# A change to a kernel

A Trainium2 kernel in Tile for eight cores. Each change is traced through the code before it is run; then its result is given, and at the end why.

## The inputs

From the reference program:

~~~python
kernel_name = 'mk_seq_postln_d1_jaxref_r8_63142f'
~~~

The reference program's inputs, by name, type and shape, before any split over the cores:

~~~text
L0_attn_x: bfloat16 [16, 512, 128]
L0_attn_Wq: bfloat16 [128, 128]
L0_attn_bq: bfloat16 [128]
L0_attn_Wk: bfloat16 [128, 128]
L0_attn_bk: bfloat16 [128]
L0_attn_Wv: bfloat16 [128, 128]
L0_attn_bv: bfloat16 [128]
L0_attn_Wo: bfloat16 [128, 128]
L0_attn_bo: bfloat16 [128]
L0_ffn_Wg: bfloat16 [128, 8]
L0_ffn_We: bfloat16 [8, 128, 128]
L0_ffn_be: bfloat16 [8, 128]
~~~

## The kernel

This version passes the check below.

~~~python
import numpy as np
import ml_dtypes
from contextlib import ExitStack
import concourse.bass as bass
from concourse import mybir
BF = mybir.dt.bfloat16
F32 = mybir.dt.float32
AF = mybir.ActivationFunctionType
OP = mybir.AluOpType
AX = mybir.AxisListType
ET = mybir.EngineType
bf16 = ml_dtypes.bfloat16
def input_shard_spec():
    return {"L0_attn_x": (("core_a", "core_b", "hbm"), None, None)}
def _consts():
    c = {}
    I = np.eye(128, dtype=np.float32)
    R = np.zeros((128, 128), np.float32)
    for h in range(16):
        for d in range(8):
            if d < 4:
                R[h * 8 + d + 4, h * 8 + d] = -1.0
            else:
                R[h * 8 + d - 4, h * 8 + d] = 1.0
    C = I - 1.0 / 128
    row0 = np.zeros((128, 128), np.float32)
    row0[0] = 1.0
    c["mats"] = np.concatenate([I, R], 1).astype(bf16)
    c["mats2"] = np.concatenate([C, np.zeros((128, 8)), np.full((128, 1), 1 / 128, np.float32), row0], 1).astype(bf16)
    theta = 1250.0 ** (-2.0 * np.arange(4) / 8)
    pos = np.arange(1, 513)
    ang = theta[:, None].astype(np.float32) * pos[None, :].astype(np.float32)
    cos = np.tile(np.cos(ang), (32, 1))
    sin = np.tile(np.sin(ang), (32, 1))
    s = 1 / np.sqrt(8.0)
    cs = np.stack([cos * s, sin * s, cos, sin], 1).astype(bf16)
    c["cs"] = np.stack([cs[:, :, :256], cs[:, :, 256:]], 0)
    km = np.zeros((128, 16), np.float32)
    for p in range(128):
        km[p, p // 8] = 1
    c["km"] = km
    return c
def kernel(tc, ins, outs):
    nc = tc.nc
    K = _consts()
    x, out = ins["L0_attn_x"], outs[0]
    d_mats = nc.inline_tensor(K["mats"], name="c_mats")
    d_mats2 = nc.inline_tensor(K["mats2"], name="c_mats2")
    d_cs = nc.inline_tensor(K["cs"], name="c_cs")
    d_km = nc.inline_tensor(K["km"], name="c_km")
    W = {k: ins["L0_attn_" + k] for k in ("Wq", "Wk", "Wv", "Wo", "bq", "bk", "bv", "bo")}
    with ExitStack() as es:
        cp = es.enter_context(tc.sbuf_pool(name="const", bufs=1))
        wk = es.enter_context(tc.sbuf_pool(name="work", bufs=2))
        sm = es.enter_context(tc.sbuf_pool(name="small", bufs=2))
        pp = es.enter_context(tc.sbuf_pool(name="ptiles", bufs=22))
        U = [(0, 0, (0, 1)), (0, 1, (0, 1)), (1, 0, (0, 1)), (1, 1, (0,)), (1, 1, (1,))]
        ps_s = es.enter_context(tc.psum_pool(name="ps_s", bufs=2))
        ps_o = es.enter_context(tc.psum_pool(name="ps_o", bufs=1))
        ps_m = es.enter_context(tc.psum_pool(name="ps_m", bufs=3))
        mats = cp.tile([128, 256], BF, name="mats")
        ident, rotm = mats[:, 0:128], mats[:, 128:256]
        M = cp.tile([128, 265], BF, name="M")
        cen, row0 = M[:, 0:128], M[:, 137:265]
        xs = [cp.tile([128, 2, 128], BF, name=f"xs{u}") for u in range(4)]
        w_sb = {k: cp.tile([128, 128], BF, name="w" + k) for k in ("Wq", "Wk", "Wv", "Wo")}
        cs = [cp.tile([128, 4, 256], BF, name=f"cs{i}") for i in range(2)]
        km = cp.tile([128, 16], F32, name="km")
        we = cp.tile([128, 8, 128], BF, name="we")
        bcol = {k: cp.tile([128, 1], BF, name="c" + k) for k in ("bq", "bk", "bv", "bo")}
        beS = cp.tile([128, 2, 128], BF, name="beS")
        def ldx(eng, u):
            eng.dma_start(out=xs[u][:], in_=x[u // 2, (u % 2) * 256:(u % 2) * 256 + 256].rearrange("(t p) d -> p t d", p=128))
        def ldb(eng, k):
            eng.dma_start(out=bcol[k][:], in_=W[k].rearrange("(p o) -> p o", o=1))
        nc.sync.dma_start(out=mats[:], in_=d_mats[:, :])
        nc.scalar.dma_start(out=w_sb["Wq"][:], in_=W["Wq"][:, :])
        ldx(nc.sync, 0)
        nc.scalar.dma_start(out=w_sb["Wk"][:], in_=W["Wk"][:, :])
        ldb(nc.sync, "bq")
        ldb(nc.scalar, "bk")
        nc.scalar.preload_act_table_set("natural_log_exp_and_others")
        nc.sync.dma_start(out=cs[0][:], in_=d_cs[0])
        nc.sync.dma_start(out=km[:], in_=d_km[:, :])
        nc.sync.dma_start(out=w_sb["Wv"][:], in_=W["Wv"][:, :])
        ldx(nc.sync, 1)
        nc.sync.dma_start(out=cs[1][:], in_=d_cs[1])
        ldx(nc.sync, 2)
        ldx(nc.sync, 3)
        nc.sync.dma_start(out=M[:], in_=d_mats2[:, :])
        nc.sync.dma_start(out=M[:, 128:136], in_=ins["L0_ffn_Wg"][:, :])
        nc.sync.dma_start(out=w_sb["Wo"][:], in_=W["Wo"][:, :])
        ldb(nc.sync, "bv")
        ldb(nc.sync, "bo")
        va = [cp.tile([128, 2, 16, 9], BF, name=f"va{u}") for u in range(4)]
        kM = [cp.tile([128, 16, 256], BF, name=f"kM{u}") for u in range(4)]
        onesm = cp.tile([128, 512], BF, name="onesm")
        nc.vector.memset(onesm[:], 1.0)
        nc.gpsimd.memset(va[0][:], 1.0)
        nc.gpsimd.memzero(kM[2][:])
        nc.gpsimd.memset(va[2][:], 1.0)
        nc.gpsimd.memset(va[1][:], 1.0)
        nc.gpsimd.memzero(kM[1][:])
        nc.gpsimd.memset(va[3][:], 1.0)
        nc.gpsimd.memzero(kM[3][:])
        nc.gpsimd.dma_start(out=we[:], in_=ins["L0_ffn_We"].rearrange("e d h -> d e h"))
        nc.gpsimd.memzero(beS[:])
        for i in range(2):
            nc.gpsimd.dma_start(out=beS[8 * i:8 * i + 8, i, :], in_=ins["L0_ffn_be"][:, :])
        epsc = cp.tile([128, 2], F32, name="epsc")
        nc.vector.memset(epsc[:, 0:1], 1e-5)
        nc.vector.memset(epsc[:, 1:2], 1e-10)
        dpad = [cp.tile([128, 128], BF, name=f"dpad{i}") for i in range(2)]
        for t in dpad:
            nc.gpsimd.memzero(t[:])
        brow = cp.tile([128, 138], BF, name="brow")
        nc.gpsimd.memzero(brow[:])
        wqT = cp.tile([128, 256], BF, name="wqT")
        wkT = cp.tile([128, 256], BF, name="wkT")
        wvT = cp.tile([128, 128], BF, name="wvT")
        woM = cp.tile([128, 138], BF, name="woM")
        brot = cp.tile([128, 2], F32, name="brot")
        bres = cp.tile([128, 1], F32, name="bres")
        csg = cp.tile([128, 8], F32, name="csg")
        xT = [cp.tile([128, 256], BF, name=f"xT{u}") for u in range(4)]
        qT = [cp.tile([128, 256], BF, name=f"qT{u}") for u in range(4)]
        oT = [cp.tile([128, 128 * len(u[2])], BF, name=f"oT{i}") for i, u in enumerate(U)]
        res = [cp.tile([128, len(u[2]), 128], BF, name=f"res{i}") for i, u in enumerate(U)]
        every = [cp.tile([128, 8, 128 * len(u[2])], BF, name=f"every{i}") for i, u in enumerate(U)]
        def mt(shape, dt=F32, nm="m"):
            return ps_m.tile(shape, dt, name=nm, tag="m")
        def wprep(k, dst, n, act):
            p = mt([128, 512])
            nc.tensor.matmul(p[:, :n], w_sb[k][:], mats[:, :n], start=True, stop=True)
            if act:
                nc.scalar.copy(dst[:], p[:, :n])
            else:
                nc.vector.tensor_copy(out=dst[:], in_=p[:, :n])
        def prep_late():
            p = mt([128, 512])
            nc.tensor.matmul(p[:, :137], w_sb["Wo"][:], M[:, :137], start=True, stop=True)
            nc.tensor.matmul(p[:, 256:264], onesm[:, :128], M[:, 128:136], start=True, stop=True)
            nc.vector.tensor_copy(out=woM[:, :137], in_=p[:, :137])
            nc.vector.tensor_copy(out=csg[:], in_=p[:, 256:264])
            yield
            yield
            p = mt([128, 512])
            nc.tensor.matmul(p[:1, :137], bcol["bo"][:], M[:, :137], start=True, stop=False)
            nc.tensor.matmul(p[:1, :137], bcol["bv"][:], woM[:, :137], start=False, stop=True)
            nc.vector.tensor_copy(out=brow[:1, :137], in_=p[:1, :137])
            p = mt([128, 512])
            nc.tensor.matmul(p[:, :1], cen, bcol["bo"][:], start=True, stop=False)
            nc.tensor.matmul(p[:, :1], woM[:, 0:128], bcol["bv"][:], start=False, stop=True)
            nc.vector.tensor_copy(out=bres[:], in_=p[:, :1])
            yield
        def xpose(w, act=False):
            p = mt([128, 2, 128], BF, "mt")
            for i in range(2):
                nc.tensor.transpose(p[:, i], xs[w][:, i], ident)
            nc.vector.tensor_copy(out=xT[w][:], in_=p[:].rearrange("a b c -> a (b c)"))
        def rope_mm(w, src):
            p = mt([128, 2, 256])
            for r in range(2):
                nc.tensor.matmul(p[:, r], src[:, r * 128:(r + 1) * 128], xT[w][:], start=True, stop=True)
            return p
        def rope_dve(w, p, dst, bk, bi, ci):
            t = wk.tile([128, 2, 256], BF, name="ropet")
            for r in range(2):
                bias = bcol[bk][:] if r == 0 else brot[:, bi:bi + 1]
                nc.vector.scalar_tensor_tensor(t[:, r], p[:, r], bias, cs[w % 2][:, ci + r], op0=OP.add, op1=OP.mult)
            nc.vector.tensor_add(dst, t[:, 0], t[:, 1])
        def vproj(w):
            p = mt([128, 2, 128])
            for kb in range(2):
                nc.tensor.matmul(p[:, kb], xT[w][:, kb * 128:(kb + 1) * 128], wvT[:], start=True, stop=True)
            nc.vector.tensor_copy(out=va[w][:, :, :, 0:8], in_=p[:].rearrange("p k (h d) -> p k h d", d=8))
        def proj_q(w):
            xpose(w)
            yield
            rope_dve(w, rope_mm(w, wqT), qT[w][:], "bq", 0, 0)
            yield
        def proj_k(w):
            kk = wk.tile([128, 256], BF, name="kk")
            rope_dve(w, rope_mm(w, wkT), kk[:], "bk", 1, 2)
            for h in range(16):
                nc.sync.dma_start(out=kM[w][8 * h:8 * h + 8, h], in_=kk[8 * h:8 * h + 8, :])
            yield
            vproj(w)
            yield
        def ffn(u, tail=False):
            b, H, qts = U[u]
            nt = len(qts)
            w = b * 2 + H
            o0 = qts[0] * 128
            xTu, oTu = xT[w][:, o0:o0 + 128 * nt], oT[u][:]
            p = mt([128, 512])
            nc.tensor.matmul(p[:, :128 * nt], cen, xTu, start=True, stop=False)
            nc.tensor.matmul(p[:, :128 * nt], woM[:, 0:128], oTu, start=False, stop=True)
            rcT = wk.tile([128, 256], BF, name="rcT")
            nc.vector.tensor_scalar(rcT[:, :128 * nt], p[:, :128 * nt], bres[:], None, op0=OP.add)
            rcv = rcT[:, :128 * nt].rearrange("d (p i) -> d i p", i=nt)
            xv = xTu.rearrange("d (p i) -> d i p", i=nt)
            ov = oTu.rearrange("d (p i) -> d i p", i=nt)
            yield
            r = mt([128, nt, 256])
            for i in range(nt):
                nc.tensor.matmul(r[:, i, :137], row0, brow[:, :137], start=True, stop=False)
                nc.tensor.matmul(r[:, i, :137], xv[:, i], M[:, :137], start=False, stop=False)
                nc.tensor.matmul(r[:, i, :137], ov[:, i], woM[:, :137], start=False, stop=True)
            B = [128, nt, 8]
            lg = sm.tile([128, 2, 8], F32, name="lg")[:, :nt]
            mean = sm.tile([128, 2], F32, name="mean")[:, :nt]
            st = sm.tile([128, 2, 6], F32, name="st")[:, :nt]
            mv = sm.tile([128, 2, 2], F32, name="mv")[:, :nt]
            for i in range(nt):
                nc.vector.bn_stats(st[:, i], r[:, i, 0:128])
            nc.vector.tensor_copy(out=mean, in_=r[:, :, 136])
            for i in range(nt):
                nc.vector.bn_aggr(mv[:, i], st[:, i])
            nc.vector.tensor_tensor(lg, csg[:].unsqueeze(1).to_broadcast(B), mean.unsqueeze(2).to_broadcast(B), op=OP.mult)
            nc.vector.tensor_tensor(lg, r[:, :, 128:136], lg, op=OP.subtract)
            yield
            lnv = sm.tile([128, 2], F32, name="lnv")[:, :nt]
            rstd = sm.tile([128, 2], F32, name="rstd")[:, :nt]
            std = sm.tile([128, 2], F32, name="std")[:, :nt]
            nc.scalar.activation(lnv, mv[:, :, 1], AF.Ln, bias=epsc[:, 0:1])
            nc.scalar.activation(rstd, lnv, AF.Exp, scale=-0.5)
            nc.scalar.activation(std, lnv, AF.Exp, scale=0.5)
            top = sm.tile([128, 2, 8], F32, name="top")[:, :nt]
            for i in range(nt):
                nc.vector.max(top[:, i], lg[:, i])
            e = sm.tile([128, 2, 8], F32, name="e")[:, :nt]
            for i in range(nt):
                nc.vector.tensor_scalar(e[:, i], lg[:, i], top[:, i, 0:1], rstd[:, i:i + 1], op0=OP.subtract, op1=OP.mult)
            yield
            ee = sm.tile([128, 2, 8], F32, name="ee")[:, :nt]
            nc.scalar.activation(ee, e, AF.Exp)
            em = sm.tile([128, 2, 8], F32, name="em")[:, :nt]
            den = sm.tile([128, 2], F32, name="den")[:, :nt]
            for i in range(nt):
                nc.vector.scalar_tensor_tensor(em[:, i], lg[:, i], top[:, i, 1:2], ee[:, i], op0=OP.is_ge, op1=OP.mult)
            nc.vector.reduce_sum(den, em, axis=AX.X)
            rden = sm.tile([128, 2], F32, name="rden")[:, :nt]
            nc.vector.reciprocal(rden, den)
            disp = sm.tile([128, 2, 8], F32, name="disp")[:, :nt]
            nc.vector.tensor_tensor(disp, em, rden.unsqueeze(2).to_broadcast(B), op=OP.mult)
            dp = dpad[u % 2]
            nc.vector.tensor_tensor(dp[:, 0:8 * nt].rearrange("p (a b) -> p a b", b=8), disp, std.unsqueeze(2).to_broadcast(B), op=OP.mult)
            yield
            prod = wk.tile([128, 2, 8, 128], BF, name="prod")
            for i in range(nt):
                for eh in range(2):
                    p = mt([128, 4, 128])
                    nc.tensor.matmul(p[:], rcv[:, i], we[:, eh * 4:eh * 4 + 4], start=True, stop=True)
                    if tail and eh == 1:
                        for k in range(4):
                            nc.scalar.activation(prod[:, i, eh * 4 + k], p[:, k], AF.Copy, scale=disp[:, i, eh * 4 + k:eh * 4 + k + 1])
                    else:
                        nc.vector.tensor_tensor(prod[:, i, eh * 4:eh * 4 + 4], p[:],
                                                disp[:, i, eh * 4:eh * 4 + 4].unsqueeze(2).to_broadcast([128, 4, 128]), op=OP.mult)
                    if eh == 0 and i == nt - 1:
                        p = mt([128, 128], BF, "mt")
                        nc.tensor.transpose(p[:], dp[:], ident)
                        dT = sm.tile([128, 128], BF, name="dT")
                        nc.vector.tensor_copy(out=dT[:], in_=p[:])
                    yield
            acc = mt([128, nt, 128])
            for i in range(nt):
                nc.tensor.matmul(acc[:, i], rcv[:, i], ident, start=True, stop=False)
                nc.tensor.matmul(acc[:, i], dT[:], beS[:, i], start=False, stop=False)
                for ex in range(8):
                    nc.tensor.matmul(acc[:, i], ident, prod[:, i, ex], start=False, stop=(ex == 7))
                if i < nt - 1:
                    yield
            st2 = sm.tile([128, 2, 6], F32, name="st2")[:, :nt]
            mv2 = sm.tile([128, 2, 2], F32, name="mv2")[:, :nt]
            for i in range(nt):
                nc.vector.bn_stats(st2[:, i], acc[:, i])
            for i in range(nt):
                nc.vector.bn_aggr(mv2[:, i], st2[:, i])
            vv = sm.tile([128, 2], F32, name="vv")[:, :nt]
            nc.vector.scalar_tensor_tensor(vv, mv[:, :, 1], 1e-5, mv2[:, :, 1], op0=OP.mult, op1=OP.add)
            yield
            nc.scalar.activation(vv, vv, AF.Ln, bias=epsc[:, 1:2])
            rstd2 = sm.tile([128, 2], F32, name="rstd2")[:, :nt]
            nc.scalar.activation(rstd2, vv, AF.Exp, scale=-0.5)
            for i in range(nt):
                nc.vector.tensor_scalar(res[u][:, i], acc[:, i], mv2[:, i, 0:1], rstd2[:, i:i + 1], op0=OP.subtract, op1=OP.mult)
            with tc.collective(replica_groups=[list(range(8))], shared_outs=[every[u][:]], sems=1) as cc:
                (recv,) = cc.sems
                inc = cc.remote_dma_broadcast_einops(every[u][:], res[u][:].rearrange("p i d -> p (i d)"), remote_sem=recv, repeat="R p f -> S p R f")
                cc.wait_inc(recv, inc, acquire=[every[u][:]])
            if nt == 2:
                ovw = out.rearrange("(r c) (h p i) d -> c h p r (i d)", c=2, h=2, i=2)[b, H]
            else:
                ovw = out.rearrange("(r c) (t p) d -> c t p r d", c=2, p=128)[b, 2 * H + qts[0]]
            nc.sync.dma_start(out=ovw, in_=every[u][:])
            yield
        def mk(u, heads, kb):
            b, H, qts = U[u]
            qs = [q for q in qts if 2 * H + q >= kb]
            w = 128 * len(qs)
            n = 1024 // w
            return [(u, [(h, kb, i * w, w) for i, h in enumerate(heads[g:g + n])]) for g in range(0, len(heads), n)]
        lo, hi = list(range(8)), list(range(8, 16))
        S = []
        for hd in (lo, hi):
            S += mk(0, hd, 0) + mk(0, hd, 1)
        S += mk(1, lo, 0) + mk(1, lo, 1)
        for hd in (lo, hi):
            S += mk(2, hd, 0) + mk(2, hd, 1)
        S += mk(1, lo, 3) + mk(1, lo, 2)
        S += mk(1, hi, 0) + mk(1, hi, 1) + mk(1, hi, 3) + mk(1, hi, 2)
        for hd in (lo, hi):
            S += mk(3, hd, 2) + mk(3, hd, 0) + mk(3, hd, 1)
        for hd in (lo, hi):
            S += mk(4, hd, 3) + mk(4, hd, 0) + mk(4, hd, 1) + mk(4, hd, 2)
        pts = {}
        blk = {}
        po_t = {}
        done_g = set()
        cnt_u = {u: 16 * len(U[u][2]) for u in range(len(U))}
        def emit_scores(n):
            u, s = S[n]
            b, H, qts = U[u]
            sc = ps_s.tile([128, 1024], F32, name="sc")
            q1 = (qts[-1] + 1) * 128
            for h, kb, c0, w in s:
                nc.tensor.matmul(sc[:, c0:c0 + w], kM[b * 2 + kb // 2][:, h, (kb % 2) * 128:(kb % 2) * 128 + 128],
                                 qT[b * 2 + H][:, q1 - w:q1], start=True, stop=True)
            return sc
        def emit_exp(n, sc):
            u, s = S[n]
            b, H, qts = U[u]
            pt = pp.tile([128, 1024], BF, name="pt")
            nc.scalar.activation(pt[:], sc[:], AF.Exp)
            pts[n] = pt
            kb, w = s[0][1], s[0][3]
            q0 = qts[-1] + 1 - w // 128
            for h, _, c0, _ in s:
                for j in range(w // 128):
                    blk[(u, q0 + j, h, kb)] = (n, c0 + 128 * j)
            if 2 * H + q0 == kb:
                v = pt[:].rearrange("p (c x) -> p c x", x=w)[:, :, 0:128]
                nc.gpsimd.affine_select(out=v, in_=v, pattern=[[0, 1024 // w], [1, 128]], compare_op=OP.is_ge,
                                        fill=0.0, base=0, channel_multiplier=-1)
            out_g = []
            for h, _, _, _ in s:
                for q in qts:
                    if (u, q, h) not in done_g and all((u, q, h, k) in blk for k in range(2 * H + q + 1)):
                        done_g.add((u, q, h))
                        out_g.append((u, q, h))
            return out_g
        def emit_pv(g):
            u, q, h = g
            b, H, qts = U[u]
            if u not in po_t:
                po_t[u] = ps_o.tile([128, len(qts), 16, 9], F32, name="po")
            po = po_t[u]
            kbs = sorted(range(2 * H + q + 1), key=lambda k: blk[(u, q, h, k)][0])
            for j, kb in enumerate(kbs):
                n, c0 = blk[(u, q, h, kb)]
                nc.tensor.matmul(po[:, q - qts[0], h, :], pts[n][:, c0:c0 + 128], va[b * 2 + kb // 2][:, kb % 2, h, :],
                                 start=(j == 0), stop=(j == len(kbs) - 1))
            cnt_u[u] -= 1
            if cnt_u[u] == 0:
                f = finish_unit(u)
                next(f)
                bg.append(f)
                bg.append(ffn(u, tail=(u == len(U) - 1)))
            return len(kbs)
        def finish_unit(u):
            nt = len(U[u][2])
            po = po_t[u]
            rs = sm.tile([128, 2, 16], F32, name="rs")[:, :nt]
            nc.vector.reciprocal(rs, po[:, :, :, 8])
            on = wk.tile([128, 2, 16, 8], BF, name="on")[:, :nt]
            nc.vector.tensor_tensor(on, po[:, :, :, 0:8], rs.unsqueeze(3).to_broadcast([128, nt, 16, 8]), op=OP.mult)
            yield
            p = mt([128, 2, 128], BF, "mt")
            for i in range(nt):
                nc.tensor.transpose(p[:, i], on[:, i].rearrange("p h d -> p (h d)"), ident)
            nc.vector.tensor_copy(out=oT[u][:], in_=p[:, :nt].rearrange("a b c -> a (b c)"))
            yield
        from collections import deque
        bg = deque()
        def pump(k):
            while k > 0 and bg:
                try:
                    next(bg[0])
                    k -= 1
                except StopIteration:
                    bg.popleft()
        with tc.manual_schedule(engines={ET.PE, ET.Activation, ET.DVE}):
            p = mt([128, 512])
            for _ in range(5):
                nc.tensor.matmul(p[:], onesm[:, :128], onesm[:], start=True, stop=True)
            wprep("Wq", wqT, 256, True)
            xpose(0)
            wprep("Wk", wkT, 256, True)
            p = mt([128, 512])
            nc.tensor.matmul(p[:, 0:1], rotm, bcol["bq"][:], start=True, stop=True)
            nc.tensor.matmul(p[:, 1:2], rotm, bcol["bk"][:], start=True, stop=True)
            nc.vector.tensor_copy(out=brot[:], in_=p[:, :2])
            pq = rope_mm(0, wqT)
            pk = rope_mm(0, wkT)
            tq = wk.tile([128, 2, 256], BF, name="tq")
            for r in range(2):
                bias = bcol["bq"][:] if r == 0 else brot[:, 0:1]
                nc.scalar.activation(tq[:, r], pq[:, r], AF.Identity, bias=bias)
            kk0 = wk.tile([128, 256], BF, name="kk")
            rope_dve(0, pk, kk0[:], "bk", 1, 2)
            nc.vector.tensor_tensor(tq[:], tq[:], cs[0][:, 0:2], op=OP.mult)
            nc.vector.tensor_add(qT[0][:], tq[:, 0], tq[:, 1])
            def mask0(h, act=False):
                if act:
                    nc.scalar.activation(kM[0][:, h], kk0[:], AF.Copy, scale=km[:, h:h + 1])
                else:
                    nc.vector.tensor_scalar(kM[0][:, h], kk0[:], km[:, h:h + 1], None, op0=OP.mult)
            mask0(0)
            mask0(2, True)
            mask0(1)
            mask0(3, True)
            sc = emit_scores(0)
            for h in (4, 5, 6, 7):
                mask0(h)
            wprep("Wv", wvT, 128, False)
            sc1 = emit_scores(1)
            vproj(0)
            for h in range(8, 16):
                mask0(h)
            gens = {("q", w): proj_q(w) for w in (1, 2, 3)}
            gens.update({("k", w): proj_k(w) for w in (1, 2, 3)})
            for key in (("q", 1), ("q", 2), ("k", 2), ("k", 1)):
                bg.append(gens[key])
            bg.append(prep_late())
            bg.append(gens[("q", 3)])
            bg.append(gens[("k", 3)])
            def require(n):
                u, s = S[n]
                b, H, qts = U[u]
                need = {("q", b * 2 + H)} | {("k", b * 2 + e[1] // 2) for e in s}
                for key in need:
                    while key in gens and gens[key] in bg:
                        pump(1)
            N = len(S)
            pvq = deque()
            scs = {0: sc, 1: sc1}
            for n in range(N):
                new = emit_exp(n, scs.pop(n))
                if n + 1 < N and n + 1 not in scs:
                    require(n + 1)
                    scs[n + 1] = emit_scores(n + 1)
                cnt = 0
                while pvq and pvq[0][0] <= n - 1 and cnt < 12:
                    cnt += emit_pv(pvq.popleft()[1])
                for g in new:
                    pvq.append((n, g))
                pump(1)
            while pvq:
                emit_pv(pvq.popleft()[1])
            pump(10000)
~~~

## The check

Each version is built for the chip and then run in the instruction-level simulator with its race detector on. The run must end, and the outputs must be finite and agree with the reference within bounds. A version can fail by a data race, a semaphore race, a deadlock, NaN or inf, wrong values, a read of memory that it has not written, or a refusal by the build. The simulator fills memory that was never written with NaN and refuses most reads of bytes that still belong to an earlier tile. Tile gives a tile its slot at its first write; tiles of one tag take their slots in the order in which the code first writes them, while other ready work may be reordered; a deadlock over slots is found when the kernel is built.

## Change 1, to the kernel above

~~~diff
--- before.py
+++ after.py
@@ -1,5 +1,6 @@
 import numpy as np
 import ml_dtypes
+from collections import deque
 from contextlib import ExitStack
 import concourse.bass as bass
 from concourse import mybir
@@ -35,9 +36,9 @@
     s = 1 / np.sqrt(8.0)
     cs = np.stack([cos * s, sin * s, cos, sin], 1).astype(bf16)
     c["cs"] = np.stack([cs[:, :, :256], cs[:, :, 256:]], 0)
-    km = np.zeros((128, 16), np.float32)
+    km = np.zeros((128, 4), np.float32)
     for p in range(128):
-        km[p, p // 8] = 1
+        km[p, (p // 8) % 4] = 1
     c["km"] = km
     return c
 def kernel(tc, ins, outs):
@@ -51,13 +52,14 @@
     W = {k: ins["L0_attn_" + k] for k in ("Wq", "Wk", "Wv", "Wo", "bq", "bk", "bv", "bo")}
     with ExitStack() as es:
         cp = es.enter_context(tc.sbuf_pool(name="const", bufs=1))
-        wk = es.enter_context(tc.sbuf_pool(name="work", bufs=2))
-        sm = es.enter_context(tc.sbuf_pool(name="small", bufs=2))
-        pp = es.enter_context(tc.sbuf_pool(name="ptiles", bufs=22))
+        wk = es.enter_context(tc.sbuf_pool(name="work", bufs=4))
+        sm = es.enter_context(tc.sbuf_pool(name="small", bufs=5))
+        pp = es.enter_context(tc.sbuf_pool(name="ptiles", bufs=14))
+        M_BUFS = 3
         U = [(0, 0, (0, 1)), (0, 1, (0, 1)), (1, 0, (0, 1)), (1, 1, (0,)), (1, 1, (1,))]
         ps_s = es.enter_context(tc.psum_pool(name="ps_s", bufs=2))
         ps_o = es.enter_context(tc.psum_pool(name="ps_o", bufs=1))
-        ps_m = es.enter_context(tc.psum_pool(name="ps_m", bufs=3))
+        ps_m = es.enter_context(tc.psum_pool(name="ps_m", bufs=M_BUFS))
         mats = cp.tile([128, 256], BF, name="mats")
         ident, rotm = mats[:, 0:128], mats[:, 128:256]
         M = cp.tile([128, 265], BF, name="M")
@@ -65,7 +67,7 @@
         xs = [cp.tile([128, 2, 128], BF, name=f"xs{u}") for u in range(4)]
         w_sb = {k: cp.tile([128, 128], BF, name="w" + k) for k in ("Wq", "Wk", "Wv", "Wo")}
         cs = [cp.tile([128, 4, 256], BF, name=f"cs{i}") for i in range(2)]
-        km = cp.tile([128, 16], F32, name="km")
+        km = cp.tile([128, 4], F32, name="km")
         we = cp.tile([128, 8, 128], BF, name="we")
         bcol = {k: cp.tile([128, 1], BF, name="c" + k) for k in ("bq", "bk", "bv", "bo")}
         beS = cp.tile([128, 2, 128], BF, name="beS")
@@ -93,16 +95,13 @@
         ldb(nc.sync, "bv")
         ldb(nc.sync, "bo")
         va = [cp.tile([128, 2, 16, 9], BF, name=f"va{u}") for u in range(4)]
-        kM = [cp.tile([128, 16, 256], BF, name=f"kM{u}") for u in range(4)]
+        kM = [cp.tile([128, 4, 256], BF, name=f"kM{u}") for u in range(4)]
         onesm = cp.tile([128, 512], BF, name="onesm")
         nc.vector.memset(onesm[:], 1.0)
         nc.gpsimd.memset(va[0][:], 1.0)
-        nc.gpsimd.memzero(kM[2][:])
         nc.gpsimd.memset(va[2][:], 1.0)
         nc.gpsimd.memset(va[1][:], 1.0)
-        nc.gpsimd.memzero(kM[1][:])
         nc.gpsimd.memset(va[3][:], 1.0)
-        nc.gpsimd.memzero(kM[3][:])
         nc.gpsimd.dma_start(out=we[:], in_=ins["L0_ffn_We"].rearrange("e d h -> d e h"))
         nc.gpsimd.memzero(beS[:])
         for i in range(2):
@@ -110,7 +109,7 @@
         epsc = cp.tile([128, 2], F32, name="epsc")
         nc.vector.memset(epsc[:, 0:1], 1e-5)
         nc.vector.memset(epsc[:, 1:2], 1e-10)
-        dpad = [cp.tile([128, 128], BF, name=f"dpad{i}") for i in range(2)]
+        dpad = [cp.tile([128, 128], BF, name=f"dpad{i}") for i in range(5)]
         for t in dpad:
             nc.gpsimd.memzero(t[:])
         brow = cp.tile([128, 138], BF, name="brow")
@@ -127,87 +126,137 @@
         oT = [cp.tile([128, 128 * len(u[2])], BF, name=f"oT{i}") for i, u in enumerate(U)]
         res = [cp.tile([128, len(u[2]), 128], BF, name=f"res{i}") for i, u in enumerate(U)]
         every = [cp.tile([128, 8, 128 * len(u[2])], BF, name=f"every{i}") for i, u in enumerate(U)]
+        m_live = []
+        late = []
+        def m_free():
+            return len(m_live) < M_BUFS or not m_live[len(m_live) - M_BUFS]
         def mt(shape, dt=F32, nm="m"):
-            return ps_m.tile(shape, dt, name=nm, tag="m")
+            assert m_free()
+            m_live.append(True)
+            return len(m_live) - 1, ps_m.tile(shape, dt, name=nm, tag="m")
+        def mfree(ix):
+            m_live[ix] = False
+        def slots(k=1):
+            while any(len(m_live) + i >= M_BUFS and m_live[len(m_live) + i - M_BUFS] for i in range(k)):
+                yield
         def wprep(k, dst, n, act):
-            p = mt([128, 512])
+            ix, p = mt([128, 512])
             nc.tensor.matmul(p[:, :n], w_sb[k][:], mats[:, :n], start=True, stop=True)
             if act:
                 nc.scalar.copy(dst[:], p[:, :n])
             else:
                 nc.vector.tensor_copy(out=dst[:], in_=p[:, :n])
+            mfree(ix)
         def prep_late():
-            p = mt([128, 512])
+            yield from slots()
+            ix, p = mt([128, 512])
             nc.tensor.matmul(p[:, :137], w_sb["Wo"][:], M[:, :137], start=True, stop=True)
             nc.tensor.matmul(p[:, 256:264], onesm[:, :128], M[:, 128:136], start=True, stop=True)
+            yield
             nc.vector.tensor_copy(out=woM[:, :137], in_=p[:, :137])
             nc.vector.tensor_copy(out=csg[:], in_=p[:, 256:264])
-            yield
-            yield
-            p = mt([128, 512])
+            mfree(ix)
+            yield
+            yield from slots()
+            ix, p = mt([128, 512])
             nc.tensor.matmul(p[:1, :137], bcol["bo"][:], M[:, :137], start=True, stop=False)
             nc.tensor.matmul(p[:1, :137], bcol["bv"][:], woM[:, :137], start=False, stop=True)
+            nc.tensor.matmul(p[:, 256:257], cen, bcol["bo"][:], start=True, stop=False)
+            nc.tensor.matmul(p[:, 256:257], woM[:, 0:128], bcol["bv"][:], start=False, stop=True)
+            yield
             nc.vector.tensor_copy(out=brow[:1, :137], in_=p[:1, :137])
-            p = mt([128, 512])
-            nc.tensor.matmul(p[:, :1], cen, bcol["bo"][:], start=True, stop=False)
-            nc.tensor.matmul(p[:, :1], woM[:, 0:128], bcol["bv"][:], start=False, stop=True)
-            nc.vector.tensor_copy(out=bres[:], in_=p[:, :1])
-            yield
-        def xpose(w, act=False):
-            p = mt([128, 2, 128], BF, "mt")
+            nc.vector.tensor_copy(out=bres[:], in_=p[:, 256:257])
+            mfree(ix)
+            late.append(True)
+        def xpose_pe(w):
+            ix, p = mt([128, 2, 128], BF, "mt")
             for i in range(2):
                 nc.tensor.transpose(p[:, i], xs[w][:, i], ident)
+            return ix, p
+        def xpose_dve(w, ixp):
+            ix, p = ixp
             nc.vector.tensor_copy(out=xT[w][:], in_=p[:].rearrange("a b c -> a (b c)"))
+            mfree(ix)
         def rope_mm(w, src):
-            p = mt([128, 2, 256])
+            ix, p = mt([128, 2, 256])
             for r in range(2):
                 nc.tensor.matmul(p[:, r], src[:, r * 128:(r + 1) * 128], xT[w][:], start=True, stop=True)
-            return p
-        def rope_dve(w, p, dst, bk, bi, ci):
+            return ix, p
+        def rope_dve(w, ixp, dst, bk, bi, ci):
+            ix, p = ixp
             t = wk.tile([128, 2, 256], BF, name="ropet")
             for r in range(2):
                 bias = bcol[bk][:] if r == 0 else brot[:, bi:bi + 1]
                 nc.vector.scalar_tensor_tensor(t[:, r], p[:, r], bias, cs[w % 2][:, ci + r], op0=OP.add, op1=OP.mult)
             nc.vector.tensor_add(dst, t[:, 0], t[:, 1])
-        def vproj(w):
-            p = mt([128, 2, 128])
+            mfree(ix)
+        def masks(w, kk):
+            for j in range(4):
+                nc.vector.tensor_scalar(kM[w][:, j], kk[:], km[:, j:j + 1], None, op0=OP.mult)
+        def v_pe(w):
+            ix, p = mt([128, 2, 128])
             for kb in range(2):
                 nc.tensor.matmul(p[:, kb], xT[w][:, kb * 128:(kb + 1) * 128], wvT[:], start=True, stop=True)
+            return ix, p
+        def v_dve(w, ixp):
+            ix, p = ixp
             nc.vector.tensor_copy(out=va[w][:, :, :, 0:8], in_=p[:].rearrange("p k (h d) -> p k h d", d=8))
-        def proj_q(w):
-            xpose(w)
-            yield
-            rope_dve(w, rope_mm(w, wqT), qT[w][:], "bq", 0, 0)
-            yield
-        def proj_k(w):
+            mfree(ix)
+        def proj(w):
+            yield from slots()
+            a = xpose_pe(w)
+            yield
+            xpose_dve(w, a)
+            yield
+            yield from slots(2)
+            pq = rope_mm(w, wqT)
+            pk = rope_mm(w, wkT)
+            yield
+            rope_dve(w, pq, qT[w][:], "bq", 0, 0)
             kk = wk.tile([128, 256], BF, name="kk")
-            rope_dve(w, rope_mm(w, wkT), kk[:], "bk", 1, 2)
-            for h in range(16):
-                nc.sync.dma_start(out=kM[w][8 * h:8 * h + 8, h], in_=kk[8 * h:8 * h + 8, :])
-            yield
-            vproj(w)
-            yield
-        def ffn(u, tail=False):
+            rope_dve(w, pk, kk[:], "bk", 1, 2)
+            yield
+            yield from slots()
+            a = v_pe(w)
+            masks(w, kk)
+            yield
+            v_dve(w, a)
+        def post(u, tail=False):
             b, H, qts = U[u]
             nt = len(qts)
             w = b * 2 + H
             o0 = qts[0] * 128
+            B = [128, nt, 8]
+            po = po_t[u]
+            rs = sm.tile([128, 2, 16], F32, name="rs")[:, :nt]
+            nc.vector.reciprocal(rs, po[:, :, :, 8])
+            on = wk.tile([128, 2, 16, 8], BF, name="on")[:, :nt]
+            nc.vector.tensor_tensor(on, po[:, :, :, 0:8], rs.unsqueeze(3).to_broadcast([128, nt, 16, 8]), op=OP.mult)
+            po_free.append(u)
+            yield
+            yield from slots()
+            ix, p = mt([128, 2, 128], BF, "mt")
+            for i in range(nt):
+                nc.tensor.transpose(p[:, i], on[:, i].rearrange("p h d -> p (h d)"), ident)
+            yield
+            nc.vector.tensor_copy(out=oT[u][:], in_=p[:, :nt].rearrange("a b c -> a (b c)"))
+            mfree(ix)
+            yield
             xTu, oTu = xT[w][:, o0:o0 + 128 * nt], oT[u][:]
-            p = mt([128, 512])
-            nc.tensor.matmul(p[:, :128 * nt], cen, xTu, start=True, stop=False)
-            nc.tensor.matmul(p[:, :128 * nt], woM[:, 0:128], oTu, start=False, stop=True)
-            rcT = wk.tile([128, 256], BF, name="rcT")
-            nc.vector.tensor_scalar(rcT[:, :128 * nt], p[:, :128 * nt], bres[:], None, op0=OP.add)
-            rcv = rcT[:, :128 * nt].rearrange("d (p i) -> d i p", i=nt)
             xv = xTu.rearrange("d (p i) -> d i p", i=nt)
             ov = oTu.rearrange("d (p i) -> d i p", i=nt)
-            yield
-            r = mt([128, nt, 256])
+            while not late:
+                yield
+            yield from slots(2)
+            ir, r = mt([128, nt, 256])
             for i in range(nt):
                 nc.tensor.matmul(r[:, i, :137], row0, brow[:, :137], start=True, stop=False)
                 nc.tensor.matmul(r[:, i, :137], xv[:, i], M[:, :137], start=False, stop=False)
                 nc.tensor.matmul(r[:, i, :137], ov[:, i], woM[:, :137], start=False, stop=True)
-            B = [128, nt, 8]
+            ix, p = mt([128, 512])
+            nc.tensor.matmul(p[:, :128 * nt], cen, xTu, start=True, stop=False)
+            nc.tensor.matmul(p[:, :128 * nt], woM[:, 0:128], oTu, start=False, stop=True)
+            yield
             lg = sm.tile([128, 2, 8], F32, name="lg")[:, :nt]
             mean = sm.tile([128, 2], F32, name="mean")[:, :nt]
             st = sm.tile([128, 2, 6], F32, name="st")[:, :nt]
@@ -219,6 +268,15 @@
                 nc.vector.bn_aggr(mv[:, i], st[:, i])
             nc.vector.tensor_tensor(lg, csg[:].unsqueeze(1).to_broadcast(B), mean.unsqueeze(2).to_broadcast(B), op=OP.mult)
             nc.vector.tensor_tensor(lg, r[:, :, 128:136], lg, op=OP.subtract)
+            mfree(ir)
+            top = sm.tile([128, 2, 8], F32, name="top")[:, :nt]
+            rcT = wk.tile([128, 256], BF, name="rcT")
+            nc.vector.tensor_scalar(rcT[:, :128 * nt], p[:, :128 * nt], bres[:], None, op0=OP.add)
+            mfree(ix)
+            for i in range(nt):
+                nc.vector.max(top[:, i], lg[:, i])
+            rcv = rcT[:, :128 * nt].rearrange("d (p i) -> d i p", i=nt)
+            yield
             yield
             lnv = sm.tile([128, 2], F32, name="lnv")[:, :nt]
             rstd = sm.tile([128, 2], F32, name="rstd")[:, :nt]
@@ -226,15 +284,14 @@
             nc.scalar.activation(lnv, mv[:, :, 1], AF.Ln, bias=epsc[:, 0:1])
             nc.scalar.activation(rstd, lnv, AF.Exp, scale=-0.5)
             nc.scalar.activation(std, lnv, AF.Exp, scale=0.5)
-            top = sm.tile([128, 2, 8], F32, name="top")[:, :nt]
-            for i in range(nt):
-                nc.vector.max(top[:, i], lg[:, i])
+            yield
             e = sm.tile([128, 2, 8], F32, name="e")[:, :nt]
             for i in range(nt):
                 nc.vector.tensor_scalar(e[:, i], lg[:, i], top[:, i, 0:1], rstd[:, i:i + 1], op0=OP.subtract, op1=OP.mult)
             yield
             ee = sm.tile([128, 2, 8], F32, name="ee")[:, :nt]
             nc.scalar.activation(ee, e, AF.Exp)
+            yield
             em = sm.tile([128, 2, 8], F32, name="em")[:, :nt]
             den = sm.tile([128, 2], F32, name="den")[:, :nt]
             for i in range(nt):
@@ -244,27 +301,41 @@
             nc.vector.reciprocal(rden, den)
             disp = sm.tile([128, 2, 8], F32, name="disp")[:, :nt]
             nc.vector.tensor_tensor(disp, em, rden.unsqueeze(2).to_broadcast(B), op=OP.mult)
-            dp = dpad[u % 2]
+            dp = dpad[u]
             nc.vector.tensor_tensor(dp[:, 0:8 * nt].rearrange("p (a b) -> p a b", b=8), disp, std.unsqueeze(2).to_broadcast(B), op=OP.mult)
-            yield
             prod = wk.tile([128, 2, 8, 128], BF, name="prod")
+            dT = sm.tile([128, 128], BF, name="dT")
+            pend = []
+            def dve_prod():
+                ix, p, i, eh = pend.pop(0)
+                if eh < 0:
+                    nc.vector.tensor_copy(out=dT[:], in_=p[:])
+                elif tail and eh == 1:
+                    for k in range(4):
+                        nc.scalar.activation(prod[:, i, eh * 4 + k], p[:, k], AF.Copy, scale=disp[:, i, eh * 4 + k:eh * 4 + k + 1])
+                else:
+                    nc.vector.tensor_tensor(prod[:, i, eh * 4:eh * 4 + 4], p[:],
+                                            disp[:, i, eh * 4:eh * 4 + 4].unsqueeze(2).to_broadcast([128, 4, 128]), op=OP.mult)
+                mfree(ix)
             for i in range(nt):
                 for eh in range(2):
-                    p = mt([128, 4, 128])
+                    if pend:
+                        dve_prod()
+                    yield from slots()
+                    ix, p = mt([128, 4, 128])
                     nc.tensor.matmul(p[:], rcv[:, i], we[:, eh * 4:eh * 4 + 4], start=True, stop=True)
-                    if tail and eh == 1:
-                        for k in range(4):
-                            nc.scalar.activation(prod[:, i, eh * 4 + k], p[:, k], AF.Copy, scale=disp[:, i, eh * 4 + k:eh * 4 + k + 1])
-                    else:
-                        nc.vector.tensor_tensor(prod[:, i, eh * 4:eh * 4 + 4], p[:],
-                                                disp[:, i, eh * 4:eh * 4 + 4].unsqueeze(2).to_broadcast([128, 4, 128]), op=OP.mult)
-                    if eh == 0 and i == nt - 1:
-                        p = mt([128, 128], BF, "mt")
-                        nc.tensor.transpose(p[:], dp[:], ident)
-                        dT = sm.tile([128, 128], BF, name="dT")
-                        nc.vector.tensor_copy(out=dT[:], in_=p[:])
+                    pend.append((ix, p, i, eh))
                     yield
-            acc = mt([128, nt, 128])
+            dve_prod()
+            yield from slots()
+            ix, p = mt([128, 128], BF, "mt")
+            nc.tensor.transpose(p[:], dp[:], ident)
+            pend.append((ix, p, 0, -1))
+            yield
+            dve_prod()
+            yield
+            yield from slots()
+            ix, acc = mt([128, nt, 128])
             for i in range(nt):
                 nc.tensor.matmul(acc[:, i], rcv[:, i], ident, start=True, stop=False)
                 nc.tensor.matmul(acc[:, i], dT[:], beS[:, i], start=False, stop=False)
@@ -272,6 +343,7 @@
                     nc.tensor.matmul(acc[:, i], ident, prod[:, i, ex], start=False, stop=(ex == 7))
                 if i < nt - 1:
                     yield
+            yield
             st2 = sm.tile([128, 2, 6], F32, name="st2")[:, :nt]
             mv2 = sm.tile([128, 2, 2], F32, name="mv2")[:, :nt]
             for i in range(nt):
@@ -281,11 +353,14 @@
             vv = sm.tile([128, 2], F32, name="vv")[:, :nt]
             nc.vector.scalar_tensor_tensor(vv, mv[:, :, 1], 1e-5, mv2[:, :, 1], op0=OP.mult, op1=OP.add)
             yield
+            yield
             nc.scalar.activation(vv, vv, AF.Ln, bias=epsc[:, 1:2])
             rstd2 = sm.tile([128, 2], F32, name="rstd2")[:, :nt]
             nc.scalar.activation(rstd2, vv, AF.Exp, scale=-0.5)
+            yield
             for i in range(nt):
                 nc.vector.tensor_scalar(res[u][:, i], acc[:, i], mv2[:, i, 0:1], rstd2[:, i:i + 1], op0=OP.subtract, op1=OP.mult)
+            mfree(ix)
             with tc.collective(replica_groups=[list(range(8))], shared_outs=[every[u][:]], sems=1) as cc:
                 (recv,) = cc.sems
                 inc = cc.remote_dma_broadcast_einops(every[u][:], res[u][:].rearrange("p i d -> p (i d)"), remote_sem=recv, repeat="R p f -> S p R f")
@@ -295,26 +370,19 @@
             else:
                 ovw = out.rearrange("(r c) (t p) d -> c t p r d", c=2, p=128)[b, 2 * H + qts[0]]
             nc.sync.dma_start(out=ovw, in_=every[u][:])
-            yield
-        def mk(u, heads, kb):
+        def mk(u, gs, kb):
             b, H, qts = U[u]
             qs = [q for q in qts if 2 * H + q >= kb]
             w = 128 * len(qs)
-            n = 1024 // w
-            return [(u, [(h, kb, i * w, w) for i, h in enumerate(heads[g:g + n])]) for g in range(0, len(heads), n)]
-        lo, hi = list(range(8)), list(range(8, 16))
+            n = 512 // w
+            return [(u, [(4 * g + j0 + j, kb, 512 * gi + j * w, w) for j in range(n) for gi, g in enumerate(gs)])
+                    for j0 in range(0, 4, n)]
+        lo, hi = (0, 1), (2, 3)
         S = []
-        for hd in (lo, hi):
-            S += mk(0, hd, 0) + mk(0, hd, 1)
-        S += mk(1, lo, 0) + mk(1, lo, 1)
-        for hd in (lo, hi):
-            S += mk(2, hd, 0) + mk(2, hd, 1)
-        S += mk(1, lo, 3) + mk(1, lo, 2)
-        S += mk(1, hi, 0) + mk(1, hi, 1) + mk(1, hi, 3) + mk(1, hi, 2)
-        for hd in (lo, hi):
-            S += mk(3, hd, 2) + mk(3, hd, 0) + mk(3, hd, 1)
-        for hd in (lo, hi):
-            S += mk(4, hd, 3) + mk(4, hd, 0) + mk(4, hd, 1) + mk(4, hd, 2)
+        for u, kbs in ((0, (0, 1)), (2, (0, 1)), (1, (2, 3, 0, 1)), (3, (2, 0, 1)), (4, (3, 0, 1, 2))):
+            for gs in (lo, hi):
+                for kb in kbs:
+                    S += mk(u, gs, kb)
         pts = {}
         blk = {}
         po_t = {}
@@ -326,8 +394,9 @@
             sc = ps_s.tile([128, 1024], F32, name="sc")
             q1 = (qts[-1] + 1) * 128
             for h, kb, c0, w in s:
-                nc.tensor.matmul(sc[:, c0:c0 + w], kM[b * 2 + kb // 2][:, h, (kb % 2) * 128:(kb % 2) * 128 + 128],
-                                 qT[b * 2 + H][:, q1 - w:q1], start=True, stop=True)
+                g = slice(32 * (h // 4), 32 * (h // 4) + 32)
+                nc.tensor.matmul(sc[:, c0:c0 + w], kM[b * 2 + kb // 2][g, h % 4, (kb % 2) * 128:(kb % 2) * 128 + 128],
+                                 qT[b * 2 + H][g, q1 - w:q1], start=True, stop=True)
             return sc
         def emit_exp(n, sc):
             u, s = S[n]
@@ -364,99 +433,85 @@
                                  start=(j == 0), stop=(j == len(kbs) - 1))
             cnt_u[u] -= 1
             if cnt_u[u] == 0:
-                f = finish_unit(u)
-                next(f)
-                bg.append(f)
-                bg.append(ffn(u, tail=(u == len(U) - 1)))
+                gens.append(post(u, tail=(u == len(U) - 1)))
             return len(kbs)
-        def finish_unit(u):
-            nt = len(U[u][2])
-            po = po_t[u]
-            rs = sm.tile([128, 2, 16], F32, name="rs")[:, :nt]
-            nc.vector.reciprocal(rs, po[:, :, :, 8])
-            on = wk.tile([128, 2, 16, 8], BF, name="on")[:, :nt]
-            nc.vector.tensor_tensor(on, po[:, :, :, 0:8], rs.unsqueeze(3).to_broadcast([128, nt, 16, 8]), op=OP.mult)
-            yield
-            p = mt([128, 2, 128], BF, "mt")
-            for i in range(nt):
-                nc.tensor.transpose(p[:, i], on[:, i].rearrange("p h d -> p (h d)"), ident)
-            nc.vector.tensor_copy(out=oT[u][:], in_=p[:, :nt].rearrange("a b c -> a (b c)"))
-            yield
-        from collections import deque
-        bg = deque()
-        def pump(k):
-            while k > 0 and bg:
+        po_free = []
+        gens = []
+        def advance():
+            for g in list(gens):
                 try:
-                    next(bg[0])
-                    k -= 1
+                    next(g)
                 except StopIteration:
-                    bg.popleft()
+                    gens.remove(g)
         with tc.manual_schedule(engines={ET.PE, ET.Activation, ET.DVE}):
-            p = mt([128, 512])
+            ix, p = mt([128, 512])
             for _ in range(5):
                 nc.tensor.matmul(p[:], onesm[:, :128], onesm[:], start=True, stop=True)
+            mfree(ix)
             wprep("Wq", wqT, 256, True)
-            xpose(0)
+            a = xpose_pe(0)
+            xpose_dve(0, a)
             wprep("Wk", wkT, 256, True)
-            p = mt([128, 512])
+            ix, p = mt([128, 512])
             nc.tensor.matmul(p[:, 0:1], rotm, bcol["bq"][:], start=True, stop=True)
             nc.tensor.matmul(p[:, 1:2], rotm, bcol["bk"][:], start=True, stop=True)
             nc.vector.tensor_copy(out=brot[:], in_=p[:, :2])
-            pq = rope_mm(0, wqT)
+            mfree(ix)
+            iq, pq = rope_mm(0, wqT)
             pk = rope_mm(0, wkT)
             tq = wk.tile([128, 2, 256], BF, name="tq")
             for r in range(2):
                 bias = bcol["bq"][:] if r == 0 else brot[:, 0:1]
                 nc.scalar.activation(tq[:, r], pq[:, r], AF.Identity, bias=bias)
+            mfree(iq)
             kk0 = wk.tile([128, 256], BF, name="kk")
             rope_dve(0, pk, kk0[:], "bk", 1, 2)
             nc.vector.tensor_tensor(tq[:], tq[:], cs[0][:, 0:2], op=OP.mult)
             nc.vector.tensor_add(qT[0][:], tq[:, 0], tq[:, 1])
-            def mask0(h, act=False):
-                if act:
-                    nc.scalar.activation(kM[0][:, h], kk0[:], AF.Copy, scale=km[:, h:h + 1])
-                else:
-                    nc.vector.tensor_scalar(kM[0][:, h], kk0[:], km[:, h:h + 1], None, op0=OP.mult)
-            mask0(0)
-            mask0(2, True)
-            mask0(1)
-            mask0(3, True)
-            sc = emit_scores(0)
-            for h in (4, 5, 6, 7):
-                mask0(h)
+            for j in (0, 1):
+                nc.vector.tensor_scalar(kM[0][:, j], kk0[:], km[:, j:j + 1], None, op0=OP.mult)
+            scs = {0: emit_scores(0)}
+            for j in (2, 3):
+                nc.vector.tensor_scalar(kM[0][:, j], kk0[:], km[:, j:j + 1], None, op0=OP.mult)
             wprep("Wv", wvT, 128, False)
-            sc1 = emit_scores(1)
-            vproj(0)
-            for h in range(8, 16):
-                mask0(h)
-            gens = {("q", w): proj_q(w) for w in (1, 2, 3)}
-            gens.update({("k", w): proj_k(w) for w in (1, 2, 3)})
-            for key in (("q", 1), ("q", 2), ("k", 2), ("k", 1)):
-                bg.append(gens[key])
-            bg.append(prep_late())
-            bg.append(gens[("q", 3)])
-            bg.append(gens[("k", 3)])
+            scs[1] = emit_scores(1)
+            v_dve(0, v_pe(0))
+            pg = {w: proj(w) for w in (2, 1, 3)}
+            gens.append(pg[2])
+            starts = {1: prep_late(), 4: pg[1], 9: pg[3]}
             def require(n):
                 u, s = S[n]
                 b, H, qts = U[u]
-                need = {("q", b * 2 + H)} | {("k", b * 2 + e[1] // 2) for e in s}
-                for key in need:
-                    while key in gens and gens[key] in bg:
-                        pump(1)
+                for w in {b * 2 + H} | {b * 2 + e[1] // 2 for e in s}:
+                    while w in pg and (pg[w] in gens or pg[w] in starts.values()):
+                        if pg[w] not in gens:
+                            gens.append(pg[w])
+                            for k in [k for k, v in starts.items() if v is pg[w]]:
+                                del starts[k]
+                        advance()
             N = len(S)
             pvq = deque()
-            scs = {0: sc, 1: sc1}
+            last_u = None
             for n in range(N):
                 new = emit_exp(n, scs.pop(n))
                 if n + 1 < N and n + 1 not in scs:
                     require(n + 1)
                     scs[n + 1] = emit_scores(n + 1)
+                advance()
+                if n in starts:
+                    gens.append(starts.pop(n))
                 cnt = 0
-                while pvq and pvq[0][0] <= n - 1 and cnt < 12:
+                while pvq and pvq[0][0] <= n - 1 and cnt < 14:
+                    u = pvq[0][1][0]
+                    if u not in po_t and po_t and len(po_free) < len(po_t):
+                        break
                     cnt += emit_pv(pvq.popleft()[1])
                 for g in new:
                     pvq.append((n, g))
-                pump(1)
-            while pvq:
-                emit_pv(pvq.popleft()[1])
-            pump(10000)
+            while pvq or gens:
+                while pvq:
+                    u = pvq[0][1][0]
+                    if u not in po_t and po_t and len(po_free) < len(po_t):
+                        break
+                    emit_pv(pvq.popleft()[1])
+                advance()
~~~

### Trace

1. The diff in order.
   - `deque` import moves to the top.
   - `km` becomes [128, 4], indexed `(p // 8) % 4`.
   - Pools: `work` 2→4, `small` 2→5, `ptiles` 22→14. `ps_m` stays at 3 through `M_BUFS`.
   - `kM` becomes [128, 4, 256]; its three memzeros go. `dpad` grows to 5.
   - New `m_live`, `m_free`, `slots`, `mfree` bookkeeping for tag "m".
   - `prep_late` merges two PSUM tiles into one (columns 0:137 and 256:257).
   - `proj`, `masks` and `post` replace `proj_q`, `proj_k`, `finish_unit`, `ffn`; the 48 sync DMAs into `kM` go.
   - `mk` and `S` are regrouped by head groups of four; `emit_scores` contracts over 32 partitions.
   - Main loop: `gens` advance concurrently, `starts`, a new `require`, a `po_free` gate.

2. Score values. Head h owns rows 8h..8h+7, which lie in partitions 32*(h//4) onward with `(p // 8) % 4 == h % 4`. `kM[w][g, h % 4]` therefore keeps only head h inside the 32-row slice, and `qT[g]` supplies the same 32 rows. The product equals the old 128-row product, whose other rows were zero. Both operands start at 0, 32, 64 or 96, which the Trainium skill (TensorE) gives as the legal row-tile positions. `masks` writes all 128 partitions of each `kM[w][:, j]`, so the missing memzeros expose nothing.

3. Do two row tiles share a PSUM bank? The PSUM page warns that TensorE writes from different row tiles into one bank collide. `mk` puts group index gi at `512 * gi + j * w`. For lo, group 0 fills columns 0..511 (bank 0) and group 1 fills 512..1023 (bank 1); for hi, groups 2 and 3 do likewise. Inside one `sc` tile each bank gets one row tile. A later `sc` in the same slot follows `nc.scalar.activation(pt[:], sc[:], AF.Exp)`, which reads the finished tile. That suspicion ends there.

4. Columns. For w = 256, n = 2: columns 0, 512, 256, 768. For w = 128, n = 4: all eight 128-blocks. Every column of `sc` is written before the exp. The diagonal select views `(c x)` with x = w and touches the first 128 columns of each block. Unit 4, kb 3: q0 = 1 and 2+1 = 3, diagonal; query columns 128:256. Unit 1, kb 3: w = 128, q0 = 1, also right.

5. PSUM space: sc 2×2 banks, po 288 fp32 = 1152 B in one bank, m 3 banks; total 8. SBUF: kM falls 24 KiB and ptiles 16 KiB, while work gains two further copies of about 7.5 KiB and small stays small. The total does not grow past the old one.

6. Are 14 `pt` slots enough, given that ACT and PE are in fixed order? S has units 0: n 0–5, 2: 6–11, 1: 12–25, 3: 26–31, 4: 32–39. It is enough if, for every exp n, all PV reads of pt n-14 are issued on PE before scores n+2.
   - First trips: n=1 and n=2 issue 4 PV matmuls each; n=3 issues 14; pt 0 is done at n=3, pt 1 at n=4.
   - Unit 0 ends at n=7 and `post(0)` is appended. Unit 2 breaks on `len(po_free) < len(po_t)`; at n=8 `advance()` frees po, then 8 are issued.
   - Middle: heads 0, 4, 1, 5 of unit 1 complete at n=17 (28 matmuls), the other four at n=18. Issuing 14 a trip from n=18 to 21 frees pt 12 at 19 and pt 13 at 21. The hi half drains over 25–28; pt 20 is last read at 28.
   - Last: unit 4's lo half drains at 36–37, hi after the loop.
   
   The longest life is 8 trips, so 14 slots leave margin even for reads issued after `advance()`.

7. The one `po` slot. A new unit's first PV requires every earlier unit in `po_free`, appended right after the two DVE reads of po. At n=29 (unit 3) and n=36 (unit 4), posts 1 and 3 have had their first step. No PV waits for a read later in trace order.

8. Tag "m". Can a `mt` assert or a generator starve? `slots(k)` tests exactly indices len-3+i and allocation follows with no yield. In the prologue, indices 0–8 each free three behind: 5 and 6 (pq, pk) follow freed 2 and 3. Which generator holds a slot while asking for another? `proj` takes pq and pk together and frees both next step. `post` takes r and p by `slots(2)`, frees both before the next request, calls `dve_prod()` before each later `slots()` if `pend` holds a tile, and asks for nothing while holding acc. `prep_late` frees before its second request. With no hold-and-ask, every held slot is released by continued advances. `ix` is not overwritten between acc's `mt` and its `mfree`, since `dve_prod` has its own locals.

9. Does concurrency reuse small buffers? Each `sm` tag in `post` is used once per unit: five uses, five slots. `rcT`, `on` and `prod` have four; unit 4's would reuse unit 0's, whose post starts at n=8, some thirty advances before post(4) starts after n=39. post needs about 25 steps and stays ahead. `kk` has four uses in four slots. `dpad[u]` is private.

10. Readiness. `pg[2]` runs n=0..5 in six steps and ends before scores 6; `require` otherwise pumps to StopIteration, so `v_dve` precedes the PVs on `va`. `pg[1]` starts at 4 (needed at 12) and `pg[3]` at 9 (needed at 26). Score 0 needs `kM[0]` j 0, 1, both written; score 1 needs j 2, 3, written before it. `post` loops on `while not late`, set after `brow`, `bres`, `woM`, `csg`.

11. Accumulation groups. In `prep_late`, the row group stops before the 256:257 group starts; the second `first_mm` clears bits, not the finished data. `acc[:, 0]` finishes before `acc[:, 1]` starts, and the yield between lets in only matmuls to other banks. Each `r[:, i]` group also closes before the next.

12. Collectives: the block contains no yield, so generators cannot interleave inside it, and every core traces the same order. How the collective waits are placed is not printed.

13. Weighing: no fault was followed to a failure. The riskiest new access is the 32-row score matmuls landing in one `sc` tile, closed by `512 * gi + j * w`; next is the ring cut to 14, with a life of 8. The forecast is that the version passes.

Verdict before the run: it passes the check (chance of passing: 88 in 100).

### Result

The version passed the check.

## Why change 1 passed

A near version deadlocked:

~~~text
concourse.bass_interp.DeadlockException: Deadlock detected!
Tile mv_1419 (needed by I-1422, InstBNStatsAggregate from kernel.py::264) is waiting for a slot of tag 'mv' (without tag= or offset=, a tile's tag is its name) of pool 'small' (bufs=2); all of that tag's slots are held by mv_1153, mv_1364.
Tile m_1450 (needed by I-1451, InstMatmult from kernel.py::322) is waiting for a slot of tag 'm' (without tag= or offset=, a tile's tag is its name) of pool 'ps_m' (bufs=3); all of that tag's slots are held by m_1396, m_1400, m_1403.
If the tiles on a line above must be live at the same time, raise bufs= for their tag or give some of them another tag.
[cut]
~~~

From that version to this one (the hunks that bear on the fault; 8 others are left out):

~~~diff
--- before.py
+++ after.py
@@ -53,6 +53,6 @@
     with ExitStack() as es:
         cp = es.enter_context(tc.sbuf_pool(name="const", bufs=1))
-        wk = es.enter_context(tc.sbuf_pool(name="work", bufs=2))
-        sm = es.enter_context(tc.sbuf_pool(name="small", bufs=2))
+        wk = es.enter_context(tc.sbuf_pool(name="work", bufs=4))
+        sm = es.enter_context(tc.sbuf_pool(name="small", bufs=5))
         pp = es.enter_context(tc.sbuf_pool(name="ptiles", bufs=14))
         M_BUFS = 3
~~~

The easiest place to break is the buffer depth for several `post` generators at once. DVE and PE run in the traced order, and each `post` keeps `mv` until `nc.vector.scalar_tensor_tensor(vv, mv[:, :, 1], ...)`, its 18th segment for two query tiles.

Unit 1's `post` is first advanced at trip 29, unit 3's at 34, unit 4's after the loop. If slot stalls are left out, unit 1 is at segment 12 when unit 4 starts and at 16 when unit 4 writes `mv`. So three `mv` tiles are live.

With two slots, the third user's `bn_aggr` would wait for a release that stands later in the same DVE order. The near version's message shows this: `mv_1419`, needed by a `BNStatsAggregate`, waits while `mv_1153` and `mv_1364` hold both slots of `small` (bufs=2). The wait for `m_1450` is likely a consequence, since the evacuations of the three held `m` tiles would stand behind the stalled DVE; the message does not name that link.

`bufs=5` on `small` gives each of the five units its own slot. In `work`, four slots make unit 4 reuse unit 0's `rcT`, `on` and `prod`, long finished. The rule comes from the message and the stated slot rule. The near version was refused at build, so nothing of it reached a chip.

The trace in hindsight. The forecast was right. Step 9 decided it: "five uses, five slots" is exactly what the near version lacked. Step 8 holds too: no generator asks for an `m` slot while holding one.

Recounted and correct:
- 40 score tiles, with unit ranges 0–5, 6–11, 12–25, 26–31 and 32–39.
- The longest `pt` life is 8 trips (`pt` 13 to 21, `pt` 20 to 28).
- `po` takes 1152 bytes.
- The `kM` saving is 24 KiB.

Step 9's loose "about 25 steps" recounts to 20 yields, so 21 segments, for two query tiles without slot stalls; the conclusion stands.

Step 12 left the collective's waits open. By the settled rules, every announced count is waited for at the end of the kernel, and `acquire` orders the output DMA behind the count.

To carry over. When serial background work becomes concurrent generators on engines held to trace order, count for each tag how many generators hold a tile between its first write and its last read, and compare that with `bufs`.
